# A change to a kernel

A Trainium2 kernel in Tile. Each change is traced through the code before it is run; then its result is given, and at the end why.

## The inputs

From the reference program:

~~~python
kernel_name = 'mk_cond_seq_d2_seqx_r2_c563f6'
~~~

The reference program's inputs, by name, type and shape:

~~~text
x: float32 [8, 512, 512]
cond_2048: float32 [8, 1024]
mask_BxSx1_fk1: float32 [8, 512, 1]
mask_BxS_ff1: float32 [8, 512]
L0_cond_ln_w: float32 [512]
L0_cond_ln_b: float32 [512]
L0_cond_Wq: float32 [512, 512]
L0_cond_bq: float32 [512]
L0_cond_Wk: float32 [512, 512]
L0_cond_bk: float32 [512]
L0_cond_Wv: float32 [512, 512]
L0_cond_bv: float32 [512]
L0_cond_W_emb: float32 [1024, 1024]
L0_cond_b_emb: float32 [1024]
L0_cond_ln2_w: float32 [512]
L0_cond_ln2_b: float32 [512]
L0_cond_W_out: float32 [512, 512]
L0_cond_b_out: float32 [512]
L1_cond_norm_w: float32 [512]
L1_cond_norm_b: float32 [512]
L1_cond_q_w: float32 [512, 512]
L1_cond_q_b: float32 [512]
L1_cond_k_w: float32 [512, 512]
L1_cond_k_b: float32 [512]
L1_cond_v_w: float32 [512, 512]
L1_cond_v_b: float32 [512]
L1_cond_emb_w: float32 [1024, 1024]
L1_cond_emb_b: float32 [1024]
L1_cond_sb_norm_w: float32 [512]
L1_cond_sb_norm_b: float32 [512]
L1_cond_out_w: float32 [512, 512]
L1_cond_out_b: float32 [512]
~~~

## The kernel

This version passes the check below. Parts that the changes do not touch are left out, as marked.

~~~python
from contextlib import ExitStack
from itertools import chain, islice
import concourse.bass as bass
import concourse.tile as tile
from concourse import mybir
from concourse.masks import make_identity
from concourse._compat import with_exitstack
F32 = mybir.dt.float32
F32R = mybir.dt.float32r
AF = mybir.ActivationFunctionType
ALU = mybir.AluOpType
AX = mybir.AxisListType
B, S, D, TE = 8, 512, 512, 1024
P = 128
NC = S // P
ND = D // P
EPS = 1e-5
MASK = 1.0e6
MM = 216
TR = 107
COLS = {"ln_w": 4, "ln_b": 4, "ln2_w": 4, "ln2_b": 4, "b_emb": 8, "mask": 32}
COL = {}
_n = 0
for _l in ("L0", "L1"):
    for _k, _w in COLS.items():
        COL[_l, _k] = _n
        _n += _w
@with_exitstack
def kernel_body(ctx: ExitStack, tc: tile.TileContext, x, cond, mask0, mask1, w0, w1, out):
    nc = tc.nc
    layers = {"L0": w0, "L1": w1}
    masks = {"L0": mask0, "L1": mask1}
    const = ctx.enter_context(tc.tile_pool(name="const", bufs=1))
    wp = ctx.enter_context(tc.tile_pool(name="wp", bufs=1))
    sb = ctx.enter_context(tc.tile_pool(name="sb", bufs=2))
    sm = ctx.enter_context(tc.tile_pool(name="sm", bufs=2))
    ps = ctx.enter_context(tc.tile_pool(name="ps", bufs=2, space=bass.MemoryType.PSUM))
    dr = ctx.enter_context(tc.tile_pool(name="dr", bufs=1, space=bass.MemoryType.DRAM))
    BUFS = {"xc": 4, "xT": 8, "v": 4, "A": 11, "hl": 2, "yT": 4, "y": 3, "stk": 6, "z": 1, "h": 1}
    BUFS.update({"bWq": 1, "bWk": 1, "bWv": 1})
    BANKS = {"mm": 2, "S": 2, "ST": 2, "a": 1, "d": 1}
    def big(tag, name, dtype=F32, shape=(P, 512)):
        return sb.tile(list(shape), dtype, name=name, tag=tag, bufs=BUFS[tag])
    def bank(tag, name, parts=P):
        return ps.tile([parts, 512], F32, name=name, tag=tag, bufs=BANKS[tag])
    def mm_bank(name):
        return bank("mm", name)
    def chunk(i):
        return slice(i * P, (i + 1) * P)
    full = slice(0, 512)
    ident = const.tile([P, P], F32, name="ident")
    make_identity(nc, ident)
    mhalf = const.tile([P, NC], F32, name="mhalf")
    nc.gpsimd.memset(mhalf, -0.5)
    cols = const.tile([P, 112], F32, name="cols")
    def load_cols(l, keys, queue):
        n = sum(COLS[k] for k in keys)
        base = COL[l, keys[0]]
        rows = big("A", f"rows{l}{base}", shape=(n, P))
        for k in keys:
            r = COL[l, k] - base
            if k == "mask":
                src = masks[l].rearrange("b (c p) -> (b c) p", p=P)
            else:
                src = layers[l][k].rearrange("(r c) -> r c", c=P)
            queue.dma_start(rows[r : r + COLS[k], :], src)
        return rows, base, n
    def prep_cols(rows, base, n):
        cps = mm_bank(f"cps{base}")
        nc.tensor.transpose(cps[:, :n], rows, ident[:n, :n])
        nc.vector.tensor_copy(cols[:, base : base + n], cps[:, :n])
    def col(l, k, i):
        c = COL[l, k] + i
        return cols[:, c : c + 1]
    sel8 = const.tile([P, 8], F32, name="sel8")
# ... lines 76 to 78 left out
    eg = const.tile([P, 4, 32], F32, name="eg")
# ... lines 80 to 82 left out
    lows = const.tile([P, 1], F32, name="lows")
    nc.vector.tensor_reduce(lows, ident[:, 1:34:32], AX.X, ALU.add, negate=True)
    mbd = {}
    def load_mask():
        mrow = big("v", "mrow", shape=(2 * B, 512))
        for i, l in enumerate(masks):
            nc.scalar.dma_start(mrow[B * i : B * i + B], masks[l])
        return mrow
    def prep_mask(mrow):
        nc.gpsimd.tensor_scalar(mrow, mrow, -1.0, MASK, ALU.add, ALU.mult)
        mhl = big("hl", "mhl", F32R, (2 * B, 2, 512))
        nc.gpsimd.tensor_scalar(mhl[:, 0, :], mrow, 1.0, 0.0, ALU.mult, ALU.add)
        nc.gpsimd.tensor_tensor(mhl[:, 1, :], mrow, mhl[:, 0, :].bitcast(F32), ALU.subtract)
        d = dr.tile([2 * B, 2, 512], F32, name="mbd")
        nc.gpsimd.dma_start(d, mhl.bitcast(F32))
        mbd["L0"], mbd["L1"] = d[0:B], d[B : 2 * B]
    W = {"L0": {}, "L1": {}}
    def load_w(l, k):
        raw = big("stk", f"raw{l}{k}", shape=(P, ND, 512))
        for j in range(ND):
            nc.sync.dma_start(raw[:, j, :], layers[l][k][chunk(j), :])
        W[l]["raw" + k] = raw
    def split_w(l, k):
        raw = W[l]["raw" + k]
        W[l][k] = ([], [])
        for j in range(ND):
            hi = wp.tile([P, 512], F32R, name=f"{l}{k}h{j}", tag=f"{k}h{j}")
            lo = wp.tile([P, 512], F32R, name=f"{l}{k}l{j}", tag=f"{k}l{j}")
# ... lines 111 to 121 left out
    ROW = {"Wq": 0, "Wk": 32}
    def bias_begin(l):
        bf = big("y", f"bf{l}", shape=(64, 512))
        nc.gpsimd.memset(bf, 0.0)
        W[l]["lnb"] = big("y", f"lnb{l}", shape=(P, ND, P))
        W[l]["bf"], W[l]["bps"] = bf, bank("a", f"bps{l}", 64)
    def bias_load(l, keys, queue):
        for k in keys:
            r = ROW[k]
            queue.dma_start(W[l]["bf"][r : r + 2, :], layers[l]["b" + k[1]].partition_broadcast(2))
    def bias_cast(l):
        c = COL[l, "ln_b"]
        nc.vector.tensor_copy(W[l]["lnb"], cols[:, c : c + ND].unsqueeze(2).broadcast_to([P, ND, P]))
    def bias_fold(l, k):
        r = slice(ROW[k], ROW[k] + 32)
        bps, bf = W[l]["bps"], W[l]["bf"]
        for j in range(ND):
            nc.tensor.matmul(
                bps[r, :], W[l]["lnb"][:, j, 0:32], W[l]["raw" + k][:, j, :], start=(j == 0), stop=(j == ND - 1)
            )
        nc.vector.tensor_tensor(bf[r], bps[r], bf[r], ALU.add)
    def load_wide(l, k):
        t = big("b" + k, f"wide{l}{k}")
        nc.sync.dma_start(t, layers[l]["b" + k[1]].partition_broadcast(P))
        W[l]["wide" + k] = t
    def bias_wide(l, k):
        t = W[l]["wide" + k]
        wp_ = bank("d", f"wps{l}{k}")
        for j in range(ND):
            nc.tensor.matmul(
                wp_, W[l]["lnb"][:, j, :], W[l]["raw" + k][:, j, :], start=(j == 0), stop=(j == ND - 1)
            )
        nc.vector.tensor_tensor(t, t, wp_, ALU.add)
    def bias_rows():
        bhl = big("bWk", "bhl", F32R)
        nc.gpsimd.memset(bhl.bitcast(F32), 0.0)
        nc.gpsimd.memset(bhl[96:98].bitcast(F32), 1.0)
        W["L0"]["bhl"] = bhl
    def bias_split():
        r = slice(ROW["Wk"], ROW["Wk"] + 32)
        bf = W["L0"]["bf"]
        bhi = big("y", "bhi", F32R, (64, 512))
        nc.vector.tensor_copy(bhi[r], bf[r])
        nc.vector.scalar_tensor_tensor(
            W["L0"]["bhl"][r], bhi[r].bitcast(F32), lows[r], bf[r], ALU.mult, ALU.add
        )
    def bias_cols(l):
        bt = bank("S", "bt")
        bf = W[l]["bf"]
        for g in range(4):
            nc.tensor.transpose(bt[:, 64 * g : 64 * g + 64], bf[:, chunk(g)], ident[:64, :64])
        bc = const.tile([P, 4, 2], F32, name="bcol")
        nc.vector.tensor_copy(bc, bt[:, 0:256].rearrange("p (g c e) -> p g c e", g=4, c=2)[:, :, :, 0])
        W[l]["bcol"] = bc
    def load_bo(l):
        bo = const.tile([P, 512], F32, name=f"bo{l}", tag="bo")
        nc.sync.dma_start(bo, layers[l]["bo"].partition_broadcast(P))
        W[l]["bo"] = bo
    silT = const.tile([P, 8, 32], F32, name="silT")
    def prep_cond():
        cs = big("hl", "cs", shape=(B, TE))
        th = big("hl", "th", shape=(B, TE))
        nc.sync.dma_start(cs, cond)
        nc.gpsimd.tensor_scalar(cs, cs, 0.5, 0.0, ALU.mult, ALU.add)
        nc.scalar.activation(th, cs, AF.Tanh)
        nc.vector.scalar_tensor_tensor(cs, th, 1.0, cs, ALU.add, ALU.mult)
        cp = mm_bank("cp")
        for kb in range(8):
            nc.tensor.transpose(cp[:, 8 * kb : 8 * kb + 8], cs[:, chunk(kb)], ident[:8, :8])
        nc.gpsimd.memset(silT, 0.0)
        nc.vector.tensor_copy(silT[:, :, 0:8], cp[:, 0:64].rearrange("p (k b) -> p k b", k=8))
    def load_emb(l, queue):
        W[l]["we"] = []
        for h in range(2):
            for t in range(2):
                raw = big("stk", f"we{l}{h}{t}", shape=(P, 4, 512))
                load = queue.dma_start(
                    raw,
                    layers[l]["W_emb"][512 * t : 512 * t + 512, 512 * h : 512 * h + 512].rearrange(
                        "(k p) e -> p k e", p=P
                    ),
                )
                tc.keep_in_program_order(load)
                W[l]["we"].append(raw)
    def prep_emb(l):
        ssb = []
        for h in range(2):
            ep = mm_bank(f"ep{l}{h}")
            for t in range(2):
                raw = W[l]["we"][2 * h + t]
                for cg in range(4):
                    nc.tensor.matmul(
                        ep[32 * cg : 32 * cg + 32, :], silT[:, 4 * t + cg, :], raw[:, cg, :],
                        start=(t == 0), stop=(t == 1),
                    )
                yield 4 * MM
            ev = big("y", f"ev{l}{h}")
            nc.vector.tensor_copy(ev, ep)
            sp = mm_bank(f"sp{l}{h}")
            for j in range(ND):
                nc.tensor.matmul(sp[:, 8 * j : 8 * j + 8], ev[:, chunk(j)], sel8, start=True, stop=True)
                yield 2 * MM
            t = const.tile([P, ND, 8], F32, name=f"emb{l}{h}")
            for j in range(ND):
                nc.vector.tensor_scalar(
                    t[:, j, :], sp[:, 8 * j : 8 * j + 8], col(l, "b_emb", 4 * h + j), None, ALU.add
                )
            ssb.append(t)
        sc = const.tile([P, ND, 8], F32, name=f"sc{l}")
        sh = const.tile([P, ND, 8], F32, name=f"sh{l}")
        nc.vector.tensor_scalar(ssb[0], ssb[0], 1.0, None, ALU.add)
        for j in range(ND):
            nc.vector.tensor_scalar(sc[:, j, :], ssb[0][:, j, :], col(l, "ln2_w", j), None, ALU.mult)
            nc.vector.scalar_tensor_tensor(
                sh[:, j, :], ssb[0][:, j, :], col(l, "ln2_b", j), ssb[1][:, j, :], ALU.mult, ALU.add
            )
        for t in (sc, sh):
            nc.vector.tensor_scalar(t, t, 0.5, None, ALU.mult)
        W[l]["sc"], W[l]["sh"] = sc, sh
    def normalize(srcs, tag, dve=False):
        s, n = tag[0], len(srcs)
        mv = sm.tile([P, NC, 2], F32, name=f"mv{tag}", tag="mv" + s)
        for c in range(n):
            st = sm.tile([P, 6], F32, name=f"st{tag}{c}", tag="st" + s)
            nc.vector.bn_stats(st, srcs[c])
            nc.vector.bn_aggr(mv[:, c, :], st)
        ve = sm.tile([P, NC], F32, name=f"ve{tag}", tag="ve" + s)
        nc.gpsimd.tensor_scalar(ve[:, :n], mv[:, :n, 1], 1.0, EPS, ALU.mult, ALU.add)
        rstd = sm.tile([P, NC], F32, name=f"rs{tag}", tag="rs" + s)
        nc.gpsimd.tensor_tensor(rstd[:, :n], ve[:, :n], mhalf[:, :n], ALU.pow)
        if not dve:
            nm = sm.tile([P, NC], F32, name=f"nm{tag}", tag="nm" + s)
            nc.gpsimd.tensor_scalar(nm[:, :n], mv[:, :n, 0], -1.0, 0.0, ALU.mult, ALU.add)
        for c in range(n):
            if dve:
                nc.vector.tensor_scalar(
                    srcs[c], srcs[c], mv[:, c, 0:1], rstd[:, c : c + 1], ALU.subtract, ALU.mult
                )
                continue
            nc.gpsimd.tensor_scalar(
                srcs[c], srcs[c], nm[:, c : c + 1], rstd[:, c : c + 1], ALU.add, ALU.mult
            )
    st = {}
    def load_x(l, b, src, dve=False):
        xs = []
        for c in range(NC):
            xt = big("xc", f"x{l}{b}{c}")
            nc.sync.dma_start(xt, src[chunk(c), :])
            xs.append(xt)
        normalize(xs, f"f{l}{b}", dve)
        st[l, "xs", b] = xs
    def behind(first, after):
        tc.add_manual_dep(
            first.ins, after.ins.name,
            mybir.DependencyInfo(mybir.DependencyClass.NoSync, mybir.DependencyReason.DATA),
            reason="burst",
        )
    def run(gen):
        for _ in gen:
            pass
    def mix(a, b, na, nb):
        a, b = iter(a), iter(b)
        live = [True, True]
        while any(live):
            for i, (g, n) in enumerate(((a, na), (b, nb))):
                for _ in range(n):
                    c = next(g, None)
                    if c is None:
                        live[i] = False
                        break
                    yield c
    def pair(l, b, name):
        if l == "L1" or (name == "x" and b % 2 == 0):
            return lambda j: [big("xT", f"{name}{p}{l}{b}{j}", F32R) for p in "hl"]
        blocks = [big("stk", f"{name}{p}{l}{b}", F32R, (P, ND, 512)) for p in "hl"]
        return lambda j: [t[:, j, :] for t in blocks]
    def transpose_x(l, b, tag="mm"):
        xs = st.pop((l, "xs", b))
        hi, lo = [], []
# ... lines 301 to 311 left out
        st[l, "xT", b] = (hi, lo)
    def project(pt, left, right, lsl, rsl, extra=None):
        n = 3 * ND + (extra is not None)
        i = 0
# ... lines 316 to 322 left out
        if extra is not None:
            nc.tensor.matmul(pt, extra[0], extra[1], start=False, stop=True)
            yield MM
    def values(l, b):
        vs = st[l, "v", b] = []
        for c in range(NC):
            vp = mm_bank(f"vp{l}{b}{c}")
            yield from project(vp, st[l, "xT", b], W[l]["Wv"], chunk(c), full)
            t = big("v", f"v{l}{b}{c}")
            m = col(l, "mask", 4 * b + c)
            nc.scalar.activation(t, vp, AF.Copy, scale=m)
            nc.vector.scalar_tensor_tensor(t, W[l]["wideWv"], m, t, ALU.mult, ALU.add)
            vs.append(t)
    def hidden(l, b, tag="mm"):
        ys = st.pop((l, "ys", b))
        sc, sh = W[l]["sc"], W[l]["sh"]
        hh, hl = [], []
# ... lines 340 to 357 left out
    def output(l, b, res, dst, chunks=range(NC), per=NC, tag="y"):
        h = st[l, "h", b]
        for c in chunks:
            xr = big(tag, f"xr{l}{b}{c}")
            nc.sync.dma_start(xr, res[chunk(c), :])
            (nc.vector if per < NC else nc.gpsimd).tensor_tensor(xr, xr, W[l]["bo"], ALU.add)
            op = mm_bank(f"op{l}{b}{c}")
            yield from project(op, h[c // per], W[l]["Wo"], chunk(c % per), full)
            nc.vector.tensor_tensor(xr, xr, op, ALU.add)
            nc.sync.dma_start(dst[chunk(c), :], xr)
    x1 = [dr.tile([S, D], F32, name=f"x1_{b}") for b in range(B)]
    def l0_k(b):
# ... lines 370 to 373 left out
        ks = sm.tile([P, 4], F32, name=f"ks{b}", tag="ks")
        ke = []
        for i in range(4):
            kp = mm_bank(f"kp{b}{i}")
            yield from project(kp, W["L0"]["Wk"], st["L0", "xT", b], chunk(i), full, (W["L0"]["bhl"][:, chunk(i)], kr))
            nm = sm.tile([P, 1], F32, name=f"km{b}{i}", tag="km")
# ... lines 380 to 383 left out
        rk = sm.tile([P, 4], F32, name=f"rk{b}", tag="rk")
        nc.vector.reciprocal(rk, ks)
        st["ke", b], st["rk", b] = ke, rk
    def l0_kn(b):
        ke = st.pop(("ke", b))
        kn = []
        for c in range(NC):
            tp = bank("S", f"kt{b}{c}")
            for i in range(4):
                nc.tensor.transpose(tp[:, chunk(i)], ke[i][:, chunk(c)], ident)
                yield TR
            t = big("A", f"kn{b}{c}")
            nc.scalar.copy(t, tp)
            kn.append(t)
        st["kn", b] = kn
    def l0_att(b):
        kn, vs, rk = st.pop(("kn", b)), st.pop(("L0", "v", b)), st.pop(("rk", b))
        at = bank("a", f"at{b}")
        for i in range(4):
            for c in range(NC):
                for u in range(2):
                    h = slice(P * i + 64 * u, P * i + 64 * u + 64)
                    nc.tensor.matmul(
                        at[64 * u : 64 * u + 64, 64 * i : 64 * i + 64],
                        kn[c][:, h],
                        vs[c][:, h],
                        start=(c == 0),
                        stop=(c == NC - 1),
                    )
        ab = big("hl", f"ab{b}", shape=(P, 4, 130))
        nc.gpsimd.memset(ab, 0.0)
        nc.gpsimd.memset(ab[0:64, :, 128:129], 1.0)
        nc.gpsimd.memset(ab[64:128, :, 129:130], 1.0)
        at4 = at[:, 0:256].rearrange("p (i e) -> p i e", i=4)
        for u in range(2):
            r = slice(64 * u, 64 * u + 64)
            nc.vector.tensor_tensor(
                ab[r, :, r], at4[r], rk[r].unsqueeze(2).broadcast_to([64, 4, 64]), ALU.mult
            )
        st["ab", b] = ab
    def l0_q(b):
        qe = []
        for c in range(NC):
            qp = mm_bank(f"qp{b}{c}")
            yield from project(qp, st["L0", "xT", b], W["L0"]["Wq"], chunk(c), full)
            t = big("A", f"qe{b}{c}")
            t3 = t.rearrange("p (h d) -> p h d", h=8)
            nc.vector.tensor_tensor(t, qp, W["L0"]["wideWq"], ALU.add)
            qm = sm.tile([P, 8], F32, name=f"qm{b}{c}", tag="qm")
            nc.vector.tensor_reduce(qm, t3, AX.X, ALU.max)
# ... lines 434 to 437 left out
    def l0_y(b):
        qe, ab = st.pop(("qe", b)), st.pop(("ab", b))
# ... lines 440 to 449 left out
        for c in range(NC):
            y = big("xc", f"yL0{b}{c}")
            for hf in range(2):
# ... lines 453 to 460 left out
                rd = sm.tile([P, 2, 2], F32, name=f"rd{b}{c}{hf}", tag="rd")
                nc.vector.reciprocal(rd, y3[:, :, 128:130])
                nc.vector.tensor_tensor(
                    y[:, 256 * hf : 256 * hf + 256].rearrange("p (u h d) -> p u h d", u=2, h=2),
                    y3[:, :, 0:128].rearrange("p u (h d) -> p u h d", h=2),
                    rd.unsqueeze(3).broadcast_to([P, 2, 2, 64]),
                    ALU.mult,
                )
            ys.append(y)
        normalize(ys, f"bL0{b}")
        st["L0", "ys", b] = ys
    qst, kst = [], []
    kc = const.tile([8, 4], F32, name="kc")
    nc.vector.tensor_reduce(kc, ident[0:8, 0:8].rearrange("p (j t) -> p j t", t=2), AX.X, ALU.add)
    def l1_init(i):
        q = big("stk", f"qst{i}", F32R, (106, 4, 512))
        k = big("stk", f"kst{i}", F32R, (106, 4, 512))
        nc.gpsimd.memset(q[96:98].bitcast(F32), 1.0)
        for j in range(4):
            t = big("y", f"kc{i}{j}", F32R, (8, 512))
            nc.vector.tensor_copy(t, kc[:, j : j + 1].broadcast_to([8, 512]))
            nc.sync.dma_start(k[98:106, j, :].bitcast(F32), t.bitcast(F32))
        qst.append(q)
        kst.append(k)
    def l1_qk(G):
        b, g = divmod(G, 4)
        for k, bi in (("Wk", 1), ("Wq", 0)):
            pp = mm_bank(f"pp{k}{G}")
            yield from project(pp, W["L1"][k], st["L1", "xT", b], chunk(g), full)
            hl = big("hl", f"hl{k}{G}", F32R, (P, 2, 512))
            bias = W["L1"]["bcol"][:, g, bi : bi + 1]
            nc.scalar.activation(hl[:, 0, :], pp, AF.Identity, bias=bias)
            nc.vector.scalar_tensor_tensor(
                hl[:, 1, :], pp, bias, hl[:, 0, :].bitcast(F32), ALU.add, ALU.subtract
            )
            d = dr.tile([P, 2, 512], F32, name=f"d{k}{G}", tag=f"d{k}", bufs=8)
            nc.sync.dma_start(d, hl.bitcast(F32))
            st["d", k, G] = d
    def l1_stack(G):
        for k, stack, order in (("Wk", kst, (0, 0, 1)), ("Wq", qst, (0, 1, 0))):
            d = st.pop(("d", k, G)).rearrange("(j p) o n -> o p j n", j=4)
            for i, o in enumerate(order):
                nc.sync.dma_start(stack[G % 3][32 * i : 32 * i + 32].bitcast(F32), d[o])
            if k == "Wk":
                nc.sync.dma_start(
                    kst[G % 3][96:98].bitcast(F32),
                    mbd["L1"][G // 4].unsqueeze(1).broadcast_to([2, 4, 512]),
                )
    def l1_max(G):
        q, k = qst[G % 3], kst[G % 3]
        nm = sm.tile([P, NC, 4], F32, name=f"nm{G}", tag="nm4")
        for c in range(NC):
            for j in range(4):
                if c or j:
                    yield
                sp = bank("S", f"s{G}{c}{j}")
                nc.tensor.matmul(sp, q[0:98, j, chunk(c)], k[0:98, j, :], start=True, stop=True)
                nc.vector.tensor_reduce(nm[:, c, j : j + 1], sp, AX.X, ALU.max, negate=True)
        yield
        mi = sm.tile([P, NC, 4, 2], F32R, name=f"mi{G}", tag="mi")
        nc.vector.tensor_copy(mi[:, :, :, 0], nm)
        nc.vector.tensor_tensor(mi[:, :, :, 1], nm, mi[:, :, :, 0].bitcast(F32), ALU.subtract)
        mp = bank("S", f"mp{G}", 8)
        for c in range(NC):
            nc.tensor.transpose(mp[:, chunk(c)], mi[:, c].bitcast(F32).rearrange("p j t -> p (j t)"), ident)
        aux = big("z", f"aux{G}", F32R, (8, 512))
        nc.scalar.copy(aux, mp)
        nc.sync.dma_start(
            q[98:106].bitcast(F32), aux.bitcast(F32).unsqueeze(1).broadcast_to([8, 4, 512])
        )
        yield
    SPARE = {(2, 2): "bWq", (2, 3): "bWk"}
    def l1_att(G):
# ... lines 534 to 538 left out
        st["yp", G] = bank("a", f"yT{G}")
        st["acc", G] = []
        for m in range(NC):
            cur = []
            for j in range(4):
                sp = bank("ST", f"t{G}{m}{j}")
                nc.tensor.matmul(sp, k[:, j, chunk(m)], q[:, j, :], start=True, stop=True)
                e = big(SPARE.get((m, j), "A"), f"e{G}{m}{j}")
                st["exp"] = nc.scalar.activation(e, sp, AF.Exp)
                cur.append(e)
                if j == 1 and m > 0:
                    l1_av(G, m - 1)
                yield
            st["e", G, m] = cur
    def l1_av(G, m):
        b, g = divmod(G, 4)
        gates = [st["exp"]]
        if m == 0 and G > 0:
            gates.append(l1_den(G - 1))
        while len(st["L1", "v", b]) <= m:
            st["need"]()
        es, yp = st.pop(("e", G, m)), st["yp", G]
        with tc.high_priority():
            for j in range(4):
                h = 4 * g + j
                mm = nc.tensor.matmul(
                    yp[32 * j : 32 * j + 32, :],
                    st["L1", "v", b][m][:, 32 * h : 32 * h + 32],
                    es[j],
                    start=(m == 0),
                    stop=(m == NC - 1),
                )
                for gate in gates:
                    behind(mm, gate)
        acc = st["acc", G]
        if m == 0:
            acc.extend(es)
        else:
            for j in range(4):
                eng = nc.vector if G == 4 * B - 1 or m == NC - 1 or (m == NC - 2 and j < 2) else nc.gpsimd
                st["sum", G] = eng.tensor_tensor(acc[j], acc[j], es[j], ALU.add)
        if m == NC - 1:
            t = big("yT", f"yTs{G}")
            nc.scalar.copy(t, st.pop(("yp", G)))
            st["yT", b].append(t)
    def l1_den(G):
        b, g = divmod(G, 4)
        den = st["den", b]
        acc = st.pop(("acc", G))
        with tc.high_priority():
            for j in range(4):
                mm = nc.tensor.matmul(
                    den[32 * j : 32 * j + 32, :], eg[:, g, :], acc[j], start=(g == 0), stop=(g == 3)
                )
                behind(mm, st.get("exp"))
                behind(mm, st["sum", G])
        return mm
    def l1_rden(b, tag="mm"):
        dn = big("y", f"dn{b}")
        nc.scalar.copy(dn, st.pop(("den", b)))
        dp = bank(tag, f"dp{b}")
        for c in range(NC):
            nc.tensor.transpose(dp[:, chunk(c)], dn[:, chunk(c)], ident)
            yield TR
        rd = sm.tile([P, NC, 4, 4], F32, name=f"rdd{b}", tag="rdd")
        d4 = dp.rearrange("p (c j r) -> p c j r", c=4, j=4)
        for c in range(NC):
            nc.vector.reciprocal(rd[:, c].rearrange("p g j -> p j g"), d4[:, c, :, 0:4])
        st["rd", b] = rd
    def l1_y(b, tag="mm", chunks=range(NC), dve=False):
        rd, yT = st["rd", b], st["yT", b]
        ys = []
# ... lines 611 to 653 left out
        hh, hl = (big("stk", f"h{p}{b}h{hf}", F32R, (P, ND, 256)) for p in "hl")
# ... lines 655 to 755 left out
        nxt = transpose_x("L1", 0, "S") if b == B - 1 else transpose_x("L0", b + 1, "S")
# ... lines 757 to 767 left out
    NG = 4 * B
    LEAD, STK = 4, 7
    def behind_front(b):
        if b == 0:
            return
        while ("acc", 4 * b - 1) in st:
            yield 0
        yield from l1_rden(b - 1)
        for half in (range(0, 2), range(2, 4)):
            yield from l1_y(b - 1, chunks=half)
        for c in range(NC):
            yield from l1_tail(b - 1, c)
# ... lines 780 to 793 left out
    for _ in range(LEAD):
        next(maxes)
    TAIL = 36 * TR + 48 * MM
    HEAD = 72 * MM
    NEXT = 16 * TR + 72 * MM
    for b in range(B):
# ... lines 800 to 805 left out
        def step(p):
            c = next(p[0], None)
            if not c:
                return False
            p[4] += c
            return True
        def pump(i):
            go = True
            while go:
                go = False
                for p in plan:
                    due = p[3] * min(1.0, max(0.0, (i + 1 - p[1]) / (p[2] - p[1])))
                    if p[4] < due and step(p):
                        go = True
        def need():
            for p in reversed(plan):
                if step(p):
                    return
            raise AssertionError("nothing left")
        st["need"] = need
        for g in range(4):
            G = 4 * b + g
# ... lines 828 to 839 left out
        if b < B - 1:
            for p in plan:
                while step(p):
                    pass
    l1_av(NG - 1, NC - 1)
    l1_den(NG - 1)
    b = B - 1
    run(l1_rden(b, "ST"))
    rest = plan[0][0]
    halves = (range(0, 2), range(2, 4))
    for half in halves:
        run(l1_y(b, "ST", half, True))
    for u in range(2):
        run(l1_hidden_half(b, u))
    run(rest)
    for half in halves:
        run(output("L1", b, x1[b], out[b], half, 2, "v"))
_L0 = (("ln_w", "ln_w"), ("ln_b", "ln_b"), ("Wq", "Wq"), ("bq", "bq"), ("Wk", "Wk"), ("bk", "bk"),
       ("Wv", "Wv"), ("bv", "bv"), ("W_emb", "W_emb"), ("b_emb", "b_emb"), ("ln2_w", "ln2_w"),
       ("ln2_b", "ln2_b"), ("Wo", "W_out"), ("bo", "b_out"))
_L1 = (("ln_w", "norm_w"), ("ln_b", "norm_b"), ("Wq", "q_w"), ("bq", "q_b"), ("Wk", "k_w"), ("bk", "k_b"),
       ("Wv", "v_w"), ("bv", "v_b"), ("W_emb", "emb_w"), ("b_emb", "emb_b"), ("ln2_w", "sb_norm_w"),
       ("ln2_b", "sb_norm_b"), ("Wo", "out_w"), ("bo", "out_b"))
def kernel(**inputs):
    import numpy as _np
    import concourse.bacc as _bacc
    import concourse.tile as _tile
    from concourse import mybir as _mybir
    from concourse.bass_utils import run_bass_kernel_spmd as _run
    nc = _bacc.Bacc("TRN2", target_bir_lowering=False, num_devices=1)
    arrays = {}
    def arg(name, shape=None):
        a = _np.ascontiguousarray(inputs[name])
        if shape is not None:
            a = a.reshape(shape)
        arrays[f"in_{name}"] = a
        return nc.dram_tensor(f"in_{name}", a.shape, _mybir.dt.from_np(a.dtype), kind="ExternalInput").ap()
    x = arg("x")
    cond = arg("cond_2048")
# ... lines 879 to 882 left out
    out = nc.dram_tensor("out_0", (B, S, D), F32, kind="ExternalOutput").ap()
# ... lines 884 to 888 left out
~~~

## The check

Each version is built for the chip and then run in the instruction-level simulator with its race detector on. The run must end, and the outputs must be finite and agree with the reference within bounds. A version can fail by a data race, a semaphore race, a deadlock, NaN or inf, wrong values, a read of memory that it has not written, or a refusal by the build. The simulator fills memory that was never written with NaN and refuses most reads of bytes that still belong to an earlier tile. Tile gives a tile its slot at its first write; tiles of one tag take their slots in the order in which the code first writes them, while other ready work may be reordered; a deadlock over slots is found when the kernel is built.

## Change 1, to the kernel above

~~~diff
--- before.py
+++ after.py
@@ -1,5 +1,8 @@
-from contextlib import ExitStack
+import heapq
+import re
+from contextlib import ExitStack, contextmanager
 from itertools import chain, islice
+import numpy as np
 import concourse.bass as bass
 import concourse.tile as tile
 from concourse import mybir
@@ -25,22 +28,346 @@
     for _k, _w in COLS.items():
         COL[_l, _k] = _n
         _n += _w
+ENGINES = {"tensor": "PE", "vector": "DVE", "scalar": "ACT", "gpsimd": "POOL", "sync": "SP"}
+_INDEX = {}
+def _index(shape):
+    if shape not in _INDEX:
+        _INDEX[shape] = np.arange(int(np.prod(shape))).reshape(shape)
+    return _INDEX[shape]
+def _rearranged(a, pattern, sizes):
+    left, right = (
+        [g.split() for g in re.findall(r"\(([^)]*)\)|(\S+)", side) for g in [g[0] or g[1]]]
+        for side in pattern.split("->")
+    )
+    dims = {}
+    for g, n in zip(left, a.shape):
+        known = 1
+        for k in g:
+            if k in sizes:
+                dims[k] = sizes[k]
+                known *= sizes[k]
+        for k in g:
+            if k not in sizes:
+                dims[k] = n // known
+    flat = [k for g in left for k in g]
+    a = a.reshape([dims[k] for k in flat])
+    a = a.transpose([flat.index(k) for g in right for k in g])
+    return a.reshape([int(np.prod([dims[k] for k in g])) for g in right])
+class Tile:
+    def __init__(self, pool, tag, shape, dtype, name):
+        self.pool, self.tag, self.shape, self.dtype, self.name = pool, tag, tuple(shape), dtype, name
+        self.slot, self.ap, self.seen, self.left, self.end = None, None, [], 0, 0.0
+        self.view = View(self, (), _index(self.shape), dtype)
+    def root(self):
+        if self.tag in self.pool.mixed:
+            if self.ap is None:
+                tag = f"{self.tag}_{self.slot}"
+                self.ap = self.pool.pool.tile(list(self.shape), self.dtype, name=self.name, tag=tag, bufs=1)
+            return self.ap
+        phys = self.pool.home[self.tag][self.slot or 0]
+        if self.pool.dram:
+            return phys
+        n, rest = self.shape[0], self.shape[1:]
+        ap = phys[0:n, 0 : int(np.prod(rest))]
+        if len(rest) > 1:
+            names = "abcd"[: len(rest)]
+            ap = ap.rearrange(f"p ({' '.join(names)}) -> p {' '.join(names)}", **dict(zip(names, rest)))
+        return ap
+class View:
+    def __init__(self, tile, chain, at, dtype):
+        self.tile, self.chain, self.at, self.dtype, self.shape = tile, chain, at, dtype, at.shape
+    def _then(self, what, args, kw, at, dtype=None):
+        return View(self.tile, self.chain + ((what, args, kw),), at, dtype or self.dtype)
+    def __getitem__(self, i):
+        return self._then("__getitem__", (i,), {}, self.at[i])
+    def rearrange(self, pattern, **sizes):
+        return self._then("rearrange", (pattern,), sizes, _rearranged(self.at, pattern, sizes))
+    def bitcast(self, dtype):
+        return self._then("bitcast", (dtype,), {}, self.at, dtype)
+    def unsqueeze(self, d):
+        return self._then("unsqueeze", (d,), {}, np.expand_dims(self.at, d))
+    def broadcast_to(self, shape):
+        return self._then("broadcast_to", (shape,), {}, np.broadcast_to(self.at, shape))
+    def box(self):
+        row = int(np.prod(self.tile.shape[1:]))
+        p, c = self.at // row, self.at % row
+        return int(p.min()), int(p.max()), int(c.min()), int(c.max())
+    def real(self):
+        ap = self.tile.root()
+        for what, args, kw in self.chain:
+            ap = getattr(ap, what)(*args, **kw)
+        return ap
+class Pool:
+    def __init__(self, order, pool, dram=False, psum=False, each=1, mixed=()):
+        self.order, self.pool, self.dram, self.psum = order, pool, dram, psum
+        self.mixed, self.each, self.bufs, self.tiles, self.home = mixed, each, {}, {}, {}
+    def tile(self, shape, dtype, name, tag=None, bufs=None):
+        tag = name if self.dram else tag or name
+        t = Tile(self, tag, shape, dtype, name)
+        self.bufs[tag] = max(bufs or self.each, self.bufs.get(tag, 0))
+        t.place = len(self.tiles.setdefault(tag, []))
+        self.tiles[tag].append(t)
+        return t.view
+    def build(self):
+        for tag, tiles in self.tiles.items():
+            if tag in self.mixed:
+                continue
+            kind = tiles[0].dtype
+            assert all(t.dtype == kind for t in tiles), tag
+            if self.dram:
+                self.home[tag] = [self.pool.tile(list(tiles[0].shape), kind, name=tag)]
+                continue
+            parts = max(t.shape[0] for t in tiles)
+            width = max(int(np.prod(t.shape[1:])) for t in tiles)
+            slots = {t.slot for t in tiles}
+            self.home[tag] = {
+                i: self.pool.tile([parts, width], kind, name=f"{tag}_{i}", tag=f"{tag}_{i}", bufs=1) for i in slots
+            }
+class Op:
+    __slots__ = (
+        "seq", "engines", "calls", "takes", "late", "deps", "users", "waits", "tiles", "fresh",
+        "ready", "start", "end", "engine", "bytes", "key",
+    )
+LINK = {"PE": 55.0, "ACT": 36.0, "DVE": 36.0, "POOL": 90.0, "SP": 60.0}
+WEIGHTS = 110.0
+DMA_ISSUE, DMA_LAND, DMA_RATE = 560.0, 1700.0, 330.0
+class Order:
+    def __init__(self, tc):
+        self.tc, self.ops, self.pools, self.group, self.hold = tc, [], [], None, []
+        self.either, self.key = None, None
+        for name in ENGINES:
+            setattr(self, name, _Engine(self, name))
+    def pool(self, pool, **kind):
+        self.pools.append(Pool(self, pool, **kind))
+        return self.pools[-1]
+    @contextmanager
+    def together(self, takes):
+        self.group = []
+        yield
+        calls, self.group = self.group, None
+        self.add("tensor", calls, takes, 130.0)
+    @contextmanager
+    def on(self, *engines):
+        self.either = engines
+        yield
+        self.either = None
+    def call(self, name, method, args, kw):
+        if self.group is not None:
+            self.group.append((method, args, kw))
+            return
+        if method == "dma_start":
+            n = 4 * int(np.prod(args[0].shape))
+            self.add(name, [(method, args, kw)], {name: DMA_ISSUE}, None, n)
+            return
+        names = self.either or (name,)
+        takes = {k: _takes(ENGINES[k], method, args, kw) for k in names}
+        self.add(name, [(method, args, kw)], takes, 200.0 if name == "tensor" else 0.0)
+    def add(self, name, calls, takes, late, nbytes=0):
+        if not isinstance(takes, dict):
+            takes = {name: takes}
+        o = Op()
+        o.seq, o.calls, o.late, o.bytes = len(self.ops), calls, late, nbytes
+        o.takes = {ENGINES[k]: (k, v) for k, v in takes.items()}
+        o.deps, o.users, o.tiles, o.fresh = set(), [], [], []
+        o.start = o.end = o.engine = None
+        o.key = o.seq if self.key is None else self.key
+        for t in self.hold:
+            self.touch(o, t, None, True)
+        self.hold = []
+        for method, args, kw in calls:
+            outs, ins = [args[0]], list(args[1:])
+            for k, v in kw.items():
+                (outs if k == "accum_out" else ins).append(v)
+            for v in ins:
+                if isinstance(v, View):
+                    self.touch(o, v.tile, v.box(), False)
+            for v in outs:
+                if isinstance(v, View):
+                    box = v.box()
+                    if method == "matmul":
+                        box = (*box[:2], 0, 511)
+                    self.touch(o, v.tile, box, True)
+        self.ops.append(o)
+    def touch(self, o, t, box, write):
+        if t not in o.tiles:
+            o.tiles.append(t)
+            if t.left:
+                o.deps.add(t.first)
+            else:
+                o.fresh.append(t)
+                t.first = o
+            t.left += 1
+        if box is None:
+            return
+        kept = []
+        for p, b, w in t.seen:
+            if p is o:
+                kept.append((p, b, w))
+                continue
+            hit = b[0] <= box[1] and box[0] <= b[1] and b[2] <= box[3] and box[2] <= b[3]
+            if hit and (write or w):
+                o.deps.add(p)
+            inside = box[0] <= b[0] and b[1] <= box[1] and box[2] <= b[2] and b[3] <= box[3]
+            if not (write and hit and inside):
+                kept.append((p, b, w))
+        kept.append((o, box, write))
+        t.seen = kept
+    def place(self):
+        now = {e: 0.0 for e in ENGINES.values()}
+        ready = {e: [] for e in now}
+        later = {e: [] for e in now}
+        slots = {}
+        dma = 0.0
+        for p in self.pools:
+            for tag in p.tiles:
+                n = len(p.tiles[tag]) if p.dram else p.bufs[tag]
+                slots[p, tag] = [[(0.0, i) for i in range(n)], 0, {}]
+        for o in self.ops:
+            o.waits = len(o.deps)
+            for d in o.deps:
+                d.users.append(o)
+        def offer(o):
+            asked = {}
+            for t in o.fresh:
+                room = slots[t.pool, t.tag]
+                n = asked.get((t.pool, t.tag), 0)
+                if t.place != room[1] + n or len(room[0]) <= n:
+                    room[2][room[1] if t.place == room[1] + n else t.place] = o
+                    return
+                asked[t.pool, t.tag] = n + 1
+            at = 0.0
+            for t in o.fresh:
+                room = slots[t.pool, t.tag]
+                free, t.slot = heapq.heappop(room[0])
+                room[1] += 1
+                at = max(at, free)
+            for d in o.deps:
+                if d.late is not None and d.engine in o.takes:
+                    at = max(at, d.end - d.late)
+                else:
+                    at = max(at, d.end + max(LINK[e] for e in o.takes))
+            o.ready = at
+            for e in o.takes:
+                heapq.heappush(later[e], (at, o.seq, o))
+            for t in o.fresh:
+                room = slots[t.pool, t.tag]
+                nxt = room[2].pop(room[1], None)
+                if nxt is not None:
+                    offer(nxt)
+        for o in self.ops:
+            if not o.waits:
+                offer(o)
+        done = 0
+        while done < len(self.ops):
+            best = None
+            for e in now:
+                while later[e] and later[e][0][0] <= now[e]:
+                    _, _, o = heapq.heappop(later[e])
+                    if o.start is None:
+                        heapq.heappush(ready[e], (o.key, o.seq, o))
+                while ready[e] and ready[e][0][2].start is not None:
+                    heapq.heappop(ready[e])
+                while later[e] and later[e][0][2].start is not None:
+                    heapq.heappop(later[e])
+                if ready[e]:
+                    at, o = now[e], ready[e][0][2]
+                elif later[e]:
+                    at = later[e][0][0]
+                    o = min((x for x in later[e] if x[0] <= at and x[2].start is None), key=lambda x: x[2].key)[2]
+                else:
+                    continue
+                if best is None or at < best[0]:
+                    best = (at, e, o)
+            assert best, "nothing can be placed"
+            at, e, o = best
+            o.engine, o.start = e, at
+            takes = o.takes[e][1]
+            if e == "PE" and at > now[e] + 1.0:
+                o.start += WEIGHTS
+                at = o.start
+            now[e] = at + takes
+            if o.late is None:
+                dma = max(dma, now[e]) + o.bytes / DMA_RATE
+                o.end = dma + DMA_LAND
+            else:
+                o.end = at + takes + o.late
+            done += 1
+            for t in o.tiles:
+                t.left -= 1
+                t.end = max(t.end, o.end)
+                if not t.left:
+                    room = slots[t.pool, t.tag]
+                    heapq.heappush(room[0], (t.end + 60.0, t.slot))
+                    nxt = room[2].pop(room[1], None)
+                    if nxt is not None:
+                        offer(nxt)
+            for u in o.users:
+                u.waits -= 1
+                if not u.waits:
+                    offer(u)
+        return max(o.end for o in self.ops)
+    def issue(self, nc):
+        for p in self.pools:
+            p.build()
+        with self.tc.manual_schedule():
+            for o in sorted(self.ops, key=lambda o: (o.start, o.seq)):
+                engine = getattr(nc, o.takes[o.engine][0])
+                for method, args, kw in o.calls:
+                    args = [a.real() if isinstance(a, View) else a for a in args]
+                    kw = {k: v.real() if isinstance(v, View) else v for k, v in kw.items()}
+                    getattr(engine, method)(*args, **kw)
+class _Engine:
+    def __init__(self, order, name):
+        self.order, self.name = order, name
+    def __getattr__(self, method):
+        return lambda *args, **kw: self.order.call(self.name, method, args, kw)
+def _takes(engine, method, args, kw):
+    out = args[0]
+    n = int(np.prod(out.shape[1:]))
+    ins = [a for a in args[1:] if isinstance(a, View) or hasattr(a, "shape")]
+    n = max([n] + [int(np.prod(a.shape[1:])) for a in ins]) if engine != "PE" else n
+    if engine == "PE":
+        if method == "transpose":
+            return 108.0 if n > 32 else 62.0
+        return max(62.0, n * (0.447 if args[1].dtype == F32R else 1.668))
+    if engine == "ACT":
+        t = 178.0 + 0.82 * n
+        extra = sum(hasattr(kw.get(k), "shape") for k in ("bias", "scale"))
+        return t + 93.0 * extra + (195.0 if "accum_out" in kw else 0.0)
+    if engine == "DVE":
+        if n < 64:
+            return 200.0
+        t = 150.0 + 1.045 * n
+        if method == "scalar_tensor_tensor":
+            t += 65.0
+        if method == "tensor_tensor" and not any(isinstance(a, View) and a.tile.pool.psum for a in ins):
+            t += 135.0
+        return t
+    if engine == "POOL":
+        if n < 64:
+            return 1020.0 if ALU.pow in args else 195.0
+        return {"tensor_tensor": 2.66, "tensor_scalar": 1.6}.get(method, 1.03) * n
+    raise KeyError(engine)
 @with_exitstack
 def kernel_body(ctx: ExitStack, tc: tile.TileContext, x, cond, mask0, mask1, w0, w1, out):
-    nc = tc.nc
+    real, order = tc.nc, Order(tc)
+    nc = order
     layers = {"L0": w0, "L1": w1}
     masks = {"L0": mask0, "L1": mask1}
-    const = ctx.enter_context(tc.tile_pool(name="const", bufs=1))
-    wp = ctx.enter_context(tc.tile_pool(name="wp", bufs=1))
-    sb = ctx.enter_context(tc.tile_pool(name="sb", bufs=2))
-    sm = ctx.enter_context(tc.tile_pool(name="sm", bufs=2))
-    ps = ctx.enter_context(tc.tile_pool(name="ps", bufs=2, space=bass.MemoryType.PSUM))
-    dr = ctx.enter_context(tc.tile_pool(name="dr", bufs=1, space=bass.MemoryType.DRAM))
+    const = order.pool(ctx.enter_context(tc.tile_pool(name="const", bufs=1)))
+    wp = order.pool(ctx.enter_context(tc.tile_pool(name="wp", bufs=1)))
+    sb = order.pool(ctx.enter_context(tc.tile_pool(name="sb", bufs=2)), mixed=("stk",))
+    sm = order.pool(ctx.enter_context(tc.tile_pool(name="sm", bufs=2)), each=2)
+    ps = order.pool(ctx.enter_context(tc.tile_pool(name="ps", bufs=2, space=bass.MemoryType.PSUM)), psum=True)
+    dr = order.pool(ctx.enter_context(tc.tile_pool(name="dr", bufs=1, space=bass.MemoryType.DRAM)), dram=True)
     BUFS = {"xc": 4, "xT": 8, "v": 4, "A": 11, "hl": 2, "yT": 4, "y": 3, "stk": 6, "z": 1, "h": 1}
     BUFS.update({"bWq": 1, "bWk": 1, "bWv": 1})
     BANKS = {"mm": 2, "S": 2, "ST": 2, "a": 1, "d": 1}
     def big(tag, name, dtype=F32, shape=(P, 512)):
-        return sb.tile(list(shape), dtype, name=name, tag=tag, bufs=BUFS[tag])
+        t = sb.tile(list(shape), dtype, name=name, tag=tag, bufs=BUFS[tag])
+        if tag == "stk":
+            nc.gpsimd.memset(t[:, :, 0:1].bitcast(F32), 0.0)
+        return t
     def bank(tag, name, parts=P):
         return ps.tile([parts, 512], F32, name=name, tag=tag, bufs=BANKS[tag])
     def mm_bank(name):
@@ -48,8 +375,9 @@
     def chunk(i):
         return slice(i * P, (i + 1) * P)
     full = slice(0, 512)
-    ident = const.tile([P, P], F32, name="ident")
-    make_identity(nc, ident)
+    fixed = ctx.enter_context(tc.tile_pool(name="fixed", bufs=1))
+    ident = fixed.tile([P, P], F32, name="ident")
+    make_identity(real, ident)
     mhalf = const.tile([P, NC], F32, name="mhalf")
     nc.gpsimd.memset(mhalf, -0.5)
     cols = const.tile([P, 112], F32, name="cols")
@@ -153,14 +481,14 @@
             )
         nc.vector.tensor_tensor(t, t, wp_, ALU.add)
     def bias_rows():
-        bhl = big("bWk", "bhl", F32R)
+        bhl = big("h", "bhl", F32R)
         nc.gpsimd.memset(bhl.bitcast(F32), 0.0)
         nc.gpsimd.memset(bhl[96:98].bitcast(F32), 1.0)
         W["L0"]["bhl"] = bhl
     def bias_split():
         r = slice(ROW["Wk"], ROW["Wk"] + 32)
         bf = W["L0"]["bf"]
-        bhi = big("y", "bhi", F32R, (64, 512))
+        bhi = big("y", "bhi", shape=(64, 512)).bitcast(F32R)
         nc.vector.tensor_copy(bhi[r], bf[r])
         nc.vector.scalar_tensor_tensor(
             W["L0"]["bhl"][r], bhi[r].bitcast(F32), lows[r], bf[r], ALU.mult, ALU.add
@@ -179,15 +507,16 @@
         W[l]["bo"] = bo
     silT = const.tile([P, 8, 32], F32, name="silT")
     def prep_cond():
-        cs = big("hl", "cs", shape=(B, TE))
-        th = big("hl", "th", shape=(B, TE))
-        nc.sync.dma_start(cs, cond)
-        nc.gpsimd.tensor_scalar(cs, cs, 0.5, 0.0, ALU.mult, ALU.add)
-        nc.scalar.activation(th, cs, AF.Tanh)
-        nc.vector.scalar_tensor_tensor(cs, th, 1.0, cs, ALU.add, ALU.mult)
         cp = mm_bank("cp")
-        for kb in range(8):
-            nc.tensor.transpose(cp[:, 8 * kb : 8 * kb + 8], cs[:, chunk(kb)], ident[:8, :8])
+        for t in range(2):
+            cs, th = (big("A", f"{n}{t}", shape=(B, 512)) for n in ("cs", "th"))
+            nc.sync.dma_start(cs, cond[:, 512 * t : 512 * t + 512])
+            nc.gpsimd.tensor_scalar(cs, cs, 0.5, 0.0, ALU.mult, ALU.add)
+            nc.scalar.activation(th, cs, AF.Tanh)
+            nc.vector.scalar_tensor_tensor(cs, th, 1.0, cs, ALU.add, ALU.mult)
+            for kb in range(4):
+                at = 8 * (4 * t + kb)
+                nc.tensor.transpose(cp[:, at : at + 8], cs[:, chunk(kb)], ident[:8, :8])
         nc.gpsimd.memset(silT, 0.0)
         nc.vector.tensor_copy(silT[:, :, 0:8], cp[:, 0:64].rearrange("p (k b) -> p k b", k=8))
     def load_emb(l, queue):
@@ -195,13 +524,12 @@
         for h in range(2):
             for t in range(2):
                 raw = big("stk", f"we{l}{h}{t}", shape=(P, 4, 512))
-                load = queue.dma_start(
+                queue.dma_start(
                     raw,
                     layers[l]["W_emb"][512 * t : 512 * t + 512, 512 * h : 512 * h + 512].rearrange(
                         "(k p) e -> p k e", p=P
                     ),
                 )
-                tc.keep_in_program_order(load)
                 W[l]["we"].append(raw)
     def prep_emb(l):
         ssb = []
@@ -270,12 +598,6 @@
             xs.append(xt)
         normalize(xs, f"f{l}{b}", dve)
         st[l, "xs", b] = xs
-    def behind(first, after):
-        tc.add_manual_dep(
-            first.ins, after.ins.name,
-            mybir.DependencyInfo(mybir.DependencyClass.NoSync, mybir.DependencyReason.DATA),
-            reason="burst",
-        )
     def run(gen):
         for _ in gen:
             pass
@@ -410,7 +732,7 @@
                         start=(c == 0),
                         stop=(c == NC - 1),
                     )
-        ab = big("hl", f"ab{b}", shape=(P, 4, 130))
+        ab = big("bWk", f"ab{b}", shape=(P, 4, 130))
         nc.gpsimd.memset(ab, 0.0)
         nc.gpsimd.memset(ab[0:64, :, 128:129], 1.0)
         nc.gpsimd.memset(ab[64:128, :, 129:130], 1.0)
@@ -477,9 +799,9 @@
         k = big("stk", f"kst{i}", F32R, (106, 4, 512))
         nc.gpsimd.memset(q[96:98].bitcast(F32), 1.0)
         for j in range(4):
-            t = big("y", f"kc{i}{j}", F32R, (8, 512))
-            nc.vector.tensor_copy(t, kc[:, j : j + 1].broadcast_to([8, 512]))
-            nc.sync.dma_start(k[98:106, j, :].bitcast(F32), t.bitcast(F32))
+            t = big("y", f"kc{i}{j}", shape=(8, 512))
+            nc.vector.tensor_copy(t.bitcast(F32R), kc[:, j : j + 1].broadcast_to([8, 512]))
+            nc.sync.dma_start(k[98:106, j, :].bitcast(F32), t)
         qst.append(q)
         kst.append(k)
     def l1_qk(G):
@@ -493,7 +815,7 @@
             nc.vector.scalar_tensor_tensor(
                 hl[:, 1, :], pp, bias, hl[:, 0, :].bitcast(F32), ALU.add, ALU.subtract
             )
-            d = dr.tile([P, 2, 512], F32, name=f"d{k}{G}", tag=f"d{k}", bufs=8)
+            d = dr.tile([P, 2, 512], F32, name=f"d{k}{G}")
             nc.sync.dma_start(d, hl.bitcast(F32))
             st["d", k, G] = d
     def l1_stack(G):
@@ -523,10 +845,10 @@
         mp = bank("S", f"mp{G}", 8)
         for c in range(NC):
             nc.tensor.transpose(mp[:, chunk(c)], mi[:, c].bitcast(F32).rearrange("p j t -> p (j t)"), ident)
-        aux = big("z", f"aux{G}", F32R, (8, 512))
-        nc.scalar.copy(aux, mp)
+        aux = big("z", f"aux{G}", shape=(8, 512))
+        nc.scalar.copy(aux.bitcast(F32R), mp)
         nc.sync.dma_start(
-            q[98:106].bitcast(F32), aux.bitcast(F32).unsqueeze(1).broadcast_to([8, 4, 512])
+            q[98:106].bitcast(F32), aux.unsqueeze(1).broadcast_to([8, 4, 512])
         )
         yield
     SPARE = {(2, 2): "bWq", (2, 3): "bWk"}
@@ -544,7 +866,7 @@
                 sp = bank("ST", f"t{G}{m}{j}")
                 nc.tensor.matmul(sp, k[:, j, chunk(m)], q[:, j, :], start=True, stop=True)
                 e = big(SPARE.get((m, j), "A"), f"e{G}{m}{j}")
-                st["exp"] = nc.scalar.activation(e, sp, AF.Exp)
+                nc.scalar.activation(e, sp, AF.Exp)
                 cur.append(e)
                 if j == 1 and m > 0:
                     l1_av(G, m - 1)
@@ -552,31 +874,28 @@
             st["e", G, m] = cur
     def l1_av(G, m):
         b, g = divmod(G, 4)
-        gates = [st["exp"]]
         if m == 0 and G > 0:
-            gates.append(l1_den(G - 1))
+            l1_den(G - 1)
         while len(st["L1", "v", b]) <= m:
             st["need"]()
         es, yp = st.pop(("e", G, m)), st["yp", G]
-        with tc.high_priority():
+        with order.together(985.0):
             for j in range(4):
                 h = 4 * g + j
-                mm = nc.tensor.matmul(
+                nc.tensor.matmul(
                     yp[32 * j : 32 * j + 32, :],
                     st["L1", "v", b][m][:, 32 * h : 32 * h + 32],
                     es[j],
                     start=(m == 0),
                     stop=(m == NC - 1),
                 )
-                for gate in gates:
-                    behind(mm, gate)
         acc = st["acc", G]
         if m == 0:
             acc.extend(es)
         else:
             for j in range(4):
-                eng = nc.vector if G == 4 * B - 1 or m == NC - 1 or (m == NC - 2 and j < 2) else nc.gpsimd
-                st["sum", G] = eng.tensor_tensor(acc[j], acc[j], es[j], ALU.add)
+                with order.on("gpsimd", "vector"):
+                    nc.gpsimd.tensor_tensor(acc[j], acc[j], es[j], ALU.add)
         if m == NC - 1:
             t = big("yT", f"yTs{G}")
             nc.scalar.copy(t, st.pop(("yp", G)))
@@ -585,14 +904,11 @@
         b, g = divmod(G, 4)
         den = st["den", b]
         acc = st.pop(("acc", G))
-        with tc.high_priority():
+        with order.together(900.0):
             for j in range(4):
-                mm = nc.tensor.matmul(
+                nc.tensor.matmul(
                     den[32 * j : 32 * j + 32, :], eg[:, g, :], acc[j], start=(g == 0), stop=(g == 3)
                 )
-                behind(mm, st.get("exp"))
-                behind(mm, st["sum", G])
-        return mm
     def l1_rden(b, tag="mm"):
         dn = big("y", f"dn{b}")
         nc.scalar.copy(dn, st.pop(("den", b)))
@@ -854,6 +1170,8 @@
     run(rest)
     for half in halves:
         run(output("L1", b, x1[b], out[b], half, 2, "v"))
+    order.place()
+    order.issue(real)
 _L0 = (("ln_w", "ln_w"), ("ln_b", "ln_b"), ("Wq", "Wq"), ("bq", "bq"), ("Wk", "Wk"), ("bk", "bk"),
        ("Wv", "Wv"), ("bv", "bv"), ("W_emb", "W_emb"), ("b_emb", "b_emb"), ("ln2_w", "ln2_w"),
        ("ln2_b", "ln2_b"), ("Wo", "W_out"), ("bo", "b_out"))
~~~

### Trace

1. Hunks in order.
- Imports gain `heapq`, `re`, `contextmanager`, `np`.
- New block: `Tile`, `View`, `Pool`, `Op`, `Order`, `_Engine`, `_takes`. It records calls, models a schedule (`place`) and replays it (`issue`).
- `kernel_body`: `nc = order`; all six pools are wrapped; `stk` is "mixed"; `big` adds a gpsimd memset of column 0 of each `stk` tile.
- `ident` moves to the real pool `fixed`, written through `real`.
- `bhl` moves from `bWk` to `h`; `bhi`, `kc{i}{j}` and `aux` become F32 tiles bitcast to F32R.
- `prep_cond` uses four [8,512] tiles of `A` in place of two [8,1024] of `hl`.
- `load_emb` loses `keep_in_program_order`; `behind` and its uses go.
- `ab` moves from `hl` to `bWk`; `d{k}{G}` gets one DRAM tile per G.
- `l1_av` and `l1_den` group four matmuls in `together`; the `acc` sums may go to gpsimd or vector.
- `order.place()` and `order.issue(real)` end the body.

2. Does a consumer ever replay before its producer? `issue` sorts by `(o.start, o.seq)`. In `offer`, a dependency gives `d.end - d.late` on a shared engine, which is the producer's start plus its positive `takes`. Otherwise it gives `d.end + LINK`. A DMA ends at issue plus transfer plus 1700. Every dependent therefore starts strictly later. The PE bump `o.start += WEIGHTS` is applied before `end` is formed. A reused slot carries `t.end + 60.0`, pushed only when `t.left` reaches 0, so a new tenant is replayed after the old one's last access. All recorded edges run forward in replay order.

3. Are the recorded edges enough? `touch` boxes partitions and columns and adds an edge for any overlap with a write on either side. An op that reads and writes one tile keeps its own entries through `if p is o`. A write drops only entries it covers, after adding them to `deps`. Strides are rounded out, which only adds edges. `ident` is not a `View`, so it has no recorded edge; but `make_identity(real, ident)` is traced before any replayed call, and Tile orders its readers. Real semaphores still come from Tile, over the physical tiles, in replay order.

4. Accumulation groups: could reordering let one group's start clear another's bits? A `first_mm` clears the whole bank on the quadrants it writes (the Trainium skill, PSUM). `touch` widens a matmul to `(*box[:2], 0, 511)`, so matmuls sharing partitions of one bank are chained in code order. In `l0_att`, i=0 runs c=0..3 on partitions 0–63 before i=1 starts there; u=1 uses 64–127, other quadrants. `yp` and `den` use quadrant j for each j, and `together` emits j=0..3 in order. `ep` uses quadrant cg with t=0 then t=1. Transposes keep exact boxes and may be permuted among themselves, but no accumulating group shares their banks in the printed lines. The groups stay whole.

5. Dtypes: `build` asserts one dtype per tag outside `mixed`. Printed users:
- `hl`: `mhl`, `hl{k}{G}`, both F32R, now that `cs`, `th` and `ab` have left.
- `y`: `bf`, `lnb`, `bhi`, `ev`, `kc`, `xr`, `dn`, all F32.
- `A`: `rows`, `cs`, `th`, `kn`, `qe`, `e`, all F32. `v`: `mrow`, `v`, `xr`, F32.
- `bWk`: `ab`, and `e` at (2,3), F32. `z`: `aux`, F32. `h`: `bhl`, F32R.
- `sm` tag `mi` is F32R alone; `wp` is F32R.
Other users of `z`, `h` and `xT` are in lines left out. The printed ones agree.

6. Slot order: `t.place` is fixed at the `tile()` call, where the old rule went by first write. Can a tile wait for one created earlier but written later? `lnb` is created with `bf` and first written in `bias_cast`, which needs `cols`; `cols` needs `rows` in `A` and a `cps` bank, no later `y` tile. `load_w` raws and `q`, `k` of `l1_init` get the memset at creation, so their first op has no dependency. `cp` precedes `cs` and `th`, which live in other tags. `yT{G}` in bank `a` is first written by `l1_av(G, 0)`, after G-1's copy in code. `place` is not bound to program order between ready ops, so only a cycle would stop it, and none appears here.

7. Waiter bookkeeping in `offer`: with place 0 and three `y` slots, the first three ops pop slots 0, 1 and 2 and `room[1]` reaches 3. The fourth registers under key 3. A release pushes a slot and pops key 3, re-offering it; after allocation key 4 is tried. An out-of-order tile is stored under its own place and found when `room[1]` arrives there. DRAM tags each hold one tile and one slot. No waiter is lost on this path.

8. Capacity: `A` has 11 slots. `prep_cond` asks four, released after its transposes. In attention, `acc` takes the four of m=0 and `es` the later four, with (2,2) and (2,3) in spare tags as before. `bWk` has one slot: `bhl` no longer sits there, so `ab{b}` may use it, freed after `l0_y(b)`. Whether `l0_att(b+1)` is called before `l0_y(b)` completes, and who else holds `h` while `bhl` lives, lies in lines left out; not guessed.

9. Space: `ab` is 4*130*4 = 2080 bytes, 32 above the 2048 of `bWk`; other widths are unchanged (`hl` stays at 1024 words). PSUM remains 2+2+2+1+1 = 8 banks. DRAM `d` is 64 tiles of 512 KiB, 32 MiB, against 24 GiB.

10. Views replayed: `root` gives `phys[0:n, 0:width]`, split by `rearrange` when there are several free dims. `mp` is `phys[0:8, 0:512]` of a 128-row bank. `rd` has free dims (4,4), `mi` (4,4,2), `silT` (8,32): at most four names are needed. `_rearranged("(j p) o n -> o p j n", j=4)` on (128,2,512) gives (2,32,4,512), so `d[o]` matches `stack[32*i:32*i+32]`. Broadcast and unsqueeze are mirrored in numpy and then applied to the real AP.

11. New instructions: the `stk` memset writes `t[:, :, 0:1]`, start partition 0, F32, SBUF, legal on gpsimd. Does it corrupt data? The DMA or split that follows overlaps its box, so it is ordered after. `kst` rows 0–95, 96–97 and 98–105 are all rewritten, and so are `qst` rows, row 96 on by memset and `aux`. `bhi.bitcast(F32R)` writes rows 32–63 and reads the same rows. `aux.bitcast(F32R)` is written on ScalarE and sent as F32 bytes. The `acc` sums take SBUF operands on either engine, never PSUM.

12. Cross-engine `acc` sums: each j is its own op, reading `acc[j]` written by the previous m. If m=1 lands on POOL and m=2 on DVE, the edge is recorded and Tile puts a semaphore between them. Removing `behind` drops only NoSync order hints; `l1_den` still reads `acc[j]` as a data edge. `l1_av` no longer uses the return of `l1_den`, and that return is gone.

13. Replay runs under `tc.manual_schedule()`, with dependencies pointing backwards in one global order, so per-engine queues cannot cross-wait. Each `stk` slot is a one-buffer tag whose tile is made at its first replayed write, after the previous tenant's last access.

14. Weighing: no printed line yields a race, a stale read or a cycle. The riskiest new access is reuse of one physical buffer by successive recorded tiles, closed by `heapq.heappush(room[0], (t.end + 60.0, t.slot))` under `if not t.left`. The remaining risk is a hidden use of `h`, `bWk` or an unsupported `View` method, which would show as a build failure or a placement deadlock. The forecast is a pass.

Verdict before the run: it passes the check (chance of passing: 77 in 100).

### Result

The version passed the check. It also gave the right result on a Trainium2 chip.

## Why change 1 passed

A near version deadlocked:

~~~text
DeadlockException: Deadlock detected!
Tile xhL01_509 (needed by I-510, InstMemset from kernel.py::312) is waiting for a slot of tag 'stk_3' of pool 'sb' (bufs=1); all of that tag's slots are held by rawL1Wk_442.
Tile rawL1Wq_470 (needed by I-471, InstDMACopy from kernel.py::312) is waiting for a slot of tag 'stk_4' of pool 'sb' (bufs=1); all of that tag's slots are held by weL000_324.
If the tiles on a line above must be live at the same time, raise bufs= for their tag or give some of them another tag.
  line 1196, in kernel: with _tile.TileContext(nc) as tc:
~~~

From that version to this one:

~~~diff
--- before.py
+++ after.py
@@ -184,11 +184,17 @@
             for v in outs:
                 if isinstance(v, View):
-                    self.touch(o, v.tile, v.box(), True)
+                    box = v.box()
+                    if method == "matmul":
+                        box = (*box[:2], 0, 511)
+                    self.touch(o, v.tile, box, True)
         self.ops.append(o)
     def touch(self, o, t, box, write):
         if t not in o.tiles:
             o.tiles.append(t)
-            if not t.left:
+            if t.left:
+                o.deps.add(t.first)
+            else:
                 o.fresh.append(t)
+                t.first = o
             t.left += 1
         if box is None:
@@ -361,5 +367,5 @@
         t = sb.tile(list(shape), dtype, name=name, tag=tag, bufs=BUFS[tag])
         if tag == "stk":
-            nc.gpsimd.memset(t[:, 0, 0:1].bitcast(F32), 0.0)
+            nc.gpsimd.memset(t[:, :, 0:1].bitcast(F32), 0.0)
         return t
     def bank(tag, name, parts=P):
~~~

The recorder could most easily have broken where a tile changes tenant. `place` gives a slot only to the operation holding the tile in `o.fresh`, so every other operation on that tile must follow it. The passing code makes this explicit: `if t.left: o.deps.add(t.first)`, else `t.first = o`. Together with `heapq.heappush(room[0], (t.end + 60.0, t.slot))`, no access of a new tenant is replayed before the old tenant's last one.

The near version had no `t.first`, and its `stk` memset was `t[:, 0, 0:1]`, whose box is column 0 only. In `load_w`, the copies to `raw[:, j, :]` with j = 1, 2, 3 start at columns 512, 1024 and 1536. They had no edge to that memset and could be placed before the slot was given.

The message fits: `rawL1Wq_470` is first needed by an InstDMACopy, not by its memset, while `weL000_324` still holds `stk_4`. The wait of `xhL01_509` on `rawL1Wk_442` likely has the same cause; the message does not say so.

The memset on `t[:, :, 0:1]` spans columns 0 to 1536 and also meets all four copies. Either edit alone: not run. Widening matmul boxes to 0..511 orders accumulation within PSUM banks and does not explain this message. The rule comes from the code and the message.

The trace in hindsight. The forecast was right. Steps 2, 11 and 13 decided it, but step 2's claim about a new tenant rests on the slot release alone, which the deadlocked version's diff leaves untouched; `o.deps.add(t.first)` is never quoted. Step 11 does close the `stk` loads: the memset box meets each copy. Step 14 names the right risk and closes it with the release line only. Step 10 is false in "`rd` has free dims (4,4)": it is (2,2) in `l0_y` and (4,4,4) in `l1_rden`. Step 1 is false in "column 0 of each `stk` tile": that describes the deadlocked version's memset, while `t[:, :, 0:1]` writes the first element of each of the tile's blocks. Step 4 is false in "`touch` widens a matmul": `add` sets that box before it calls `touch`. Step 8's "freed after `l0_y(b)`" rested on left-out lines, as did the other users of `z`, `h` and `xT` in step 5. The result settles the dtype, `h` and `bWk` doubts for the build and this run.

To carry over. When a kernel is recorded and replayed in a computed order, check that every access of a tile depends on the operation that takes its slot, not only those whose boxes overlap that operation's write.
